# Last-unit weights split between ScalarE and VectorE, setup buffers moved to other pools, schedule tables removed

A Trainium2 kernel in Tile, reviewed for correctness before it was run.

## The reference

~~~python
import numpy as np
import jax
import jax.numpy as jnp
def _softmax(x, axis=-1):
    return jax.nn.softmax(x, axis=axis)
def _gelu(x):
    return jax.nn.gelu(x, approximate=True)
def _silu(x):
    return jax.nn.silu(x)
def _sigmoid(x):
    return jax.nn.sigmoid(x)
def _layernorm(x, axis=-1, eps=1e-5):
    m = jnp.mean(x, axis=axis, keepdims=True)
    v = jnp.var(x, axis=axis, keepdims=True)
    return (x - m) / jnp.sqrt(v + eps)
def _scatter_add(tgt, idx, src, axis=0):
    return tgt.at[idx].add(src)
def _segment_sum(src, seg, n):
    return jax.ops.segment_sum(src, seg, n)
kernel_name = 'mk_adj_preln_d1_adj_64_b566e2'
def setup_inputs(seed: int = 0):
    np.random.seed(seed)
    _w = jnp.asarray
    def _rec_inputs():
        import jax
        import jax.numpy as jnp
        _gk = jax.random.key(seed)
        x = -9.806e-05 + 1 * jax.random.normal(jax.random.fold_in(_gk, 1), (4096, 64), jnp.float32)
        _w = (1.0 + jnp.arange(4096, dtype=jnp.float32)) ** -0.5
        _w = _w / _w.mean()
        _pij = jnp.clip(0.00390625 * _w[:, None] * _w[None, :], 0.0, 1.0)
        _a = jax.random.uniform(jax.random.fold_in(_gk, 2), (4096, 4096)) < _pij
        _af = _a.astype(jnp.float32)
        adj = _af
        return x, adj
    x, adj = _rec_inputs()
    def _L0_gnn_setup():
        import jax, jax.numpy as jnp
        import numpy as np
        N, D_IN, D_OUT = (8192, 64, 64)
        MAX_NEIGH = 100
        DECAY = 0.5
        key = jax.random.key(seed)
        k1, k2, k3, k4 = jax.random.split(key, 4)
        stdv = 1.0 / np.sqrt(D_OUT)
        inputs = {'input': jax.random.normal(k1, (N, D_IN), dtype=jnp.float32), 'adj': jax.random.randint(k2, (N, N), 0, 2).astype(jnp.float32), 'weight': jax.random.uniform(k3, (D_IN, D_OUT), minval=-stdv, maxval=stdv, dtype=jnp.float32), 'bias': jax.random.uniform(k4, (D_OUT,), minval=-stdv, maxval=stdv, dtype=jnp.float32)}
        return inputs
    _L0_gnn_all = _L0_gnn_setup()
    _L0_gnn_in = {k: v for k, v in _L0_gnn_all.items() if k in ('weight', 'bias', )}
    del _L0_gnn_all
    return {
        "x": x,
        "adj": adj,
        "L0_gnn_weight": _L0_gnn_in["weight"],
        "L0_gnn_bias": _L0_gnn_in["bias"],
    }
def reference(x, adj, L0_gnn_weight, L0_gnn_bias):
    import jax
    import jax.numpy as jnp
    def _L0_gnn_ref(input, adj, weight, bias):
        import jax, jax.numpy as jnp
        import numpy as np
        N, D_IN, D_OUT = (8192, 64, 64)
        MAX_NEIGH = 100
        DECAY = 0.5
        support = input @ weight
        mask = (adj != 0).astype(support.dtype)
        rank = jnp.cumsum(mask, axis=1)
        deg = rank[:, -1:]
        k = jnp.minimum(deg, float(MAX_NEIGH))
        pos = rank - (deg - k)
        w = mask * jnp.where(pos > 0, DECAY ** (k - pos), 0.0)
        out = w @ support + bias
        return out
    h = jnp.maximum(_layernorm(x, axis=-1), 0.0)
    x = x + _L0_gnn_ref(h, adj, L0_gnn_weight, L0_gnn_bias)
    return x
~~~

## The kernel before

This version passed the check below.

~~~python
from contextlib import ExitStack
import concourse.bass as bass
import concourse.tile as tile
from concourse import mybir
from concourse.masks import make_identity
from concourse._compat import with_exitstack
F32 = mybir.dt.float32
F32R = mybir.dt.float32r
BF16 = mybir.dt.bfloat16
F16 = mybir.dt.float16
I8 = mybir.dt.int8
I32 = mybir.dt.int32
U32 = mybir.dt.uint32
U8 = mybir.dt.uint8
AF = mybir.ActivationFunctionType
ALU = mybir.AluOpType
AX = mybir.AxisListType
PE_E, DVE_E, ACT_E, POOL_E = (nc_engine for nc_engine in (
    mybir.EngineType.PE, mybir.EngineType.DVE, mybir.EngineType.Activation, mybir.EngineType.Pool))
MAX_NEIGH = 100
EPS = 1e-5
OFF = 104
SUB = 32
UNIT = 2.0 ** -9
LN2 = 0.6931471805599453
@with_exitstack
def kernel_body(
    ctx: ExitStack,
    tc: tile.TileContext,
    x: bass.AP,
    adj: bass.AP,
    weight: bass.AP,
    bias: bass.AP,
    out: bass.AP,
):
    nc = tc.nc
    P = 128
    N, D = x.shape
    B = N // P
    E = 4
    H = 2
    HB = B // H
    CB = HB // E
    RT = N // P
    HT = RT // H
    TG = 4
    W = TG * P
    G = RT // TG
    UNITS = [(g, c * P * E, n) for g in range(G) for c, n in ((4, 4), (0, 4))]
    U = len(UNITS)
    UT = [(u, tt) for u in range(U) for tt in range(TG)]
    NT = len(UT)
    POS = [sum(UNITS[v][2] for v, _ in UT[:n]) // 2 for n in range(NT + 1)]
    NP = 2 * CB
    NA = 8
    NV = 5
    NB = 2
    const = ctx.enter_context(tc.tile_pool(name="const", bufs=1))
    setup = ctx.enter_context(tc.tile_pool(name="setup", bufs=1))
    apool = ctx.enter_context(tc.tile_pool(name="apool", bufs=NA))
    bpool = ctx.enter_context(tc.tile_pool(name="bpool", bufs=6))
    mpool = ctx.enter_context(tc.tile_pool(name="mpool", bufs=3))
    wpool = ctx.enter_context(tc.tile_pool(name="wpool", bufs=NP + 4))
    dpool = ctx.enter_context(tc.tile_pool(name="dpool", bufs=2))
    bhpool = ctx.enter_context(tc.tile_pool(name="bhpool", bufs=3))
    opool = ctx.enter_context(tc.tile_pool(name="opool", bufs=1))
    ps_t = ctx.enter_context(tc.tile_pool(name="ps_t", bufs=NB, space=bass.MemoryType.PSUM))
    ps_v = ctx.enter_context(tc.tile_pool(name="ps_v", bufs=NV, space=bass.MemoryType.PSUM))
    ps_a = ctx.enter_context(tc.tile_pool(name="ps_a", bufs=1, space=bass.MemoryType.PSUM))
    adj_v = adj.rearrange("(r p t) n -> p r t n", r=H, t=HT)
    out_v = out.rearrange("(r p t) d -> p r t d", r=H, t=HT)
    tiles = {}
    xt = apool.tile([P, N // H], F32, tag="a_sb", name="xt")
    xr = const.tile([P, H, HT, D], F32, name="xr")
    xr_v = x.rearrange("(r p t) d -> p r t d", r=H, t=HT)
    def load(n):
        u, tt = UT[n]
        g, c0, cb = UNITS[u]
        t = g * TG + tt
        tiles[n] = apool.tile([P, N // H], F32, tag="a_sb", name="a_sb")
        nc.sync.dma_start(tiles[n][:, :cb * E * P], adj_v[:, t // HT, t % HT, c0:c0 + cb * E * P])
    def fetch(r):
        nc.sync.dma_start(xr[:, r, :, :], xr_v[:, r, :, :])
    w2 = setup.tile([P, H, D], F32, name="w2")
    bias_sb = const.tile([P, 1], F32, name="bias_sb")
    def load_rest():
        nc.sync.dma_start(bias_sb[:D], bias.rearrange("(d o) -> d o", o=1))
    junk = setup.tile([P, W], BF16, name="junk")
    nc.vector.memset(junk, 0.0)
    nc.vector.memset(w2, 0.0)
    nc.vector.memset(bias_sb, 0.0)
    for h in range(H):
        nc.scalar.dma_start(w2[h * D:(h + 1) * D, h, :], weight)
    pi = setup.tile([P, 6], I32, name="pi")
    nc.gpsimd.iota(pi[:, 0:1], pattern=[[0, 1]], base=0, channel_multiplier=1)
    bits = setup.tile([P, 5], I32, name="bits")
    for i, b in enumerate((4, 96, 3, 31, 24)):
        nc.gpsimd.memset(bits[:, i:i + 1], b)
    thr, later, excess = {}, {}, {}
    for cb in sorted({cb for g, c0, cb in UNITS}):
        thr[cb] = setup.tile([P, 4, SUB], F32, name=f"thr{cb}")
        later[cb] = const.tile([P, 2, P], F16, name=f"later{cb}")
        excess[cb] = const.tile([P, 1], F32, name=f"excess{cb}")
        nc.gpsimd.memset(thr[cb], 4096.0)
        nc.gpsimd.iota(thr[cb][:, :, 4:4 + 4 * cb].rearrange("p j (a f c) -> p j a f c", f=2, c=4),
                       pattern=[[1, 4]] + [[32, 2]] * (cb == CB) + [[16, 2], [4, 4]], base=0, channel_multiplier=0,
                       allow_small_or_imprecise_dtypes=True)
        nc.gpsimd.memset(thr[cb][:, :, 0:1], -1.0)
    idx = setup.tile([P, 2, 4, SUB], F32, name="idx")
    nc.gpsimd.iota(idx, pattern=[[8, 2], [1, 4], [0, SUB]], base=4, channel_multiplier=0, allow_small_or_imprecise_dtypes=True)
    base = 257 * OFF + 1088 * (OFF - SUB + 1)
    fours = setup.tile([P, 2, 4], F32, name="fours")
    nc.gpsimd.iota(fours[:, 0, :], pattern=[[1, 4]], base=20, channel_multiplier=0, allow_small_or_imprecise_dtypes=True)
    for i, c in enumerate((1088 * UNIT, 2.0 ** 23 * UNIT, base * UNIT // 1, base * UNIT % 1)):
        nc.gpsimd.memset(fours[:, 1, i:i + 1], c)
    lane = setup.tile([P, 4, SUB], F32, name="lane")
    nc.gpsimd.iota(lane, pattern=[[0, 4], [1, SUB]], base=0, channel_multiplier=0, allow_small_or_imprecise_dtypes=True)
    ident = const.tile([P, P], F32, name="ident")
    make_identity(nc, ident)
    less = setup.tile([P, H, D], F32, name="less")
    nc.vector.memset(less, 0.0)
    ones = setup.tile([P, H], F32, name="ones")
    nc.vector.memset(ones, 0.0)
    for h in range(H):
        nc.vector.memset(ones[h * D:(h + 1) * D, h:h + 1], 1.0)
    for h in range(H):
        q = slice(h * D, (h + 1) * D)
        nc.vector.tensor_scalar(less[q, h, :], ident[q, q], -1.0 / D, None, op0=ALU.add)
    tri = const.tile([P, P], F16, name="tri")
    nc.gpsimd.memset(tri, 1.0)
    nc.gpsimd.affine_select(out=tri, in_=tri, compare_op=ALU.is_gt, fill=0.0, base=0,
                            pattern=[[-1, P]], channel_multiplier=1)
    nc.gpsimd.affine_select(out=tri.rearrange("p (b l) -> p b l", l=SUB), in_=tri.rearrange("p (b l) -> p b l", l=SUB),
                            compare_op=ALU.is_ge, fill=0.0, base=SUB - 1, pattern=[[SUB, 4], [0, SUB]], channel_multiplier=-1)
    nc.gpsimd.affine_select(out=tri, in_=tri, compare_op=ALU.not_equal, fill=-float(OFF), base=0,
                            pattern=[[-1, P]], channel_multiplier=1)
    band = const.tile([P, 2 * SUB - 4], F16, name="band")
    nc.gpsimd.memset(band, 0.0)
    for q in range(4):
        nc.gpsimd.memset(band[q * SUB:(q + 1) * SUB, SUB - 4 + q:SUB - 3 + q], 1.0)
    over = setup.tile([P, 1], F16, name="over")
    nc.gpsimd.memset(over, 136.0)
    floor = const.tile([P, 1], F32, name="floor")
    nc.gpsimd.memset(floor, -38.0 * LN2)
    pf = setup.tile([P, 6], F32, name="pf")
    row = pf[:, 4:5]
    where = const.tile([P, 2, P], F16, name="where")
    one = setup.tile([P, 1], F32, name="one")
    used = setup.tile([P, 2], F32, name="used")
    def order_of(cb):
        sub = setup.tile([P, 2], F32, name=f"sub{cb}")
        nc.vector.scalar_tensor_tensor(sub[:, 0:1], pf[:, 1:2], 8.0 if cb == CB else 2.0, pf[:, 3:4], op0=ALU.mult, op1=ALU.add)
        nc.vector.scalar_tensor_tensor(sub[:, 0:1], pf[:, 2:3], 0.125, sub[:, 0:1], op0=ALU.mult, op1=ALU.add)
        nc.vector.tensor_scalar(sub[:, 1:2], sub[:, 0:1], 16.0, None, op0=ALU.add)
        nc.vector.memset(sub[:1, 0:1], 4000.0)
        for f in range(2):
            nc.vector.tensor_scalar(later[cb][:, f, :], thr[cb].rearrange("p j r -> p (j r)"), sub[:, f:f + 1], used[:, f:f + 1],
                                    op0=ALU.is_lt, op1=ALU.mult)
    def constants(n):
        if n == 0:
            nc.vector.tensor_tensor(pi[:, 1:], pi[:, 0:1].to_broadcast([P, 5]), bits, op=ALU.bitwise_and)
            nc.vector.tensor_copy(pf, pi)
            nc.vector.tensor_scalar(used, pf[:, 5:6].to_broadcast([P, 2]), 8.0, None, op0=ALU.is_equal)
            nc.vector.memset(used[:1, 0:1], 1.0)
            nc.vector.tensor_scalar(one, row, 20.0, -1.0, op0=ALU.is_ge, op1=ALU.mult)
        elif n == 1:
            col = setup.tile([P, 5], F32, name="col")
            nc.vector.scalar_tensor_tensor(col[:, :4], fours[:, 0, :], row, fours[:, 1, :], op0=ALU.is_equal, op1=ALU.mult)
            nc.vector.reduce_sum(col[:, 4:5], col[:, 1:4], axis=AX.X)
            fixed = setup.tile([P, 4, SUB], F32, name="fixed")
            nc.vector.tensor_scalar(fixed, lane, col[:, 0:1], col[:, 4:5], op0=ALU.mult, op1=ALU.add)
            row4 = setup.tile([P, 1], F32, name="row4")
            nc.vector.tensor_scalar(row4, row, -4.0, None, op0=ALU.add)
            pick = setup.tile([P, 2, P], F32, name="pick")
            idx_v = idx.rearrange("p a j l -> p a (j l)")
            nc.vector.tensor_scalar(pick, idx_v, row, 2.0 ** -8, op0=ALU.is_equal, op1=ALU.mult)
            nc.vector.scalar_tensor_tensor(pick, idx_v, row4, pick, op0=ALU.is_equal, op1=ALU.add)
            nc.vector.scalar_tensor_tensor(where, pick, 256 * UNIT,
                                           fixed.rearrange("p j l -> p (j l)").unsqueeze(1).to_broadcast([P, 2, P]),
                                           op0=ALU.mult, op1=ALU.add)
    hr = const.tile([P, B, 2, D], F32R, name="hr")
    xs = setup.tile([P, B, D], F32, name="xs")
    sq = xs.rearrange("p (b s) d -> p b (s d)", s=2)
    rx = setup.tile([P, HB, P], F32, name="rx")
    none = ps_a.tile([P, W], F32, tag="acc", name="none")
    def warm(n):
        for i in range(n):
            nc.tensor.matmul(none, junk[:, :P], junk, start=True, stop=True)
    pxs, sqs, ns = {}, {}, {}
    def turn(h, t0):
        pv = pxs[h, t0] = ps_v.tile([P, P, 4], F32, tag="v", name="px")
        for t in range(4):
            nc.tensor.transpose(pv[:D, :, t], xr[:, h, t0 + t, :], ident)
    def turned(h, t0):
        to = xt.rearrange("d (p t) -> d p t", t=HT)[h * D:(h + 1) * D, :, t0:t0 + 4]
        nc.scalar.activation(to, pxs.pop((h, t0))[:D], AF.Copy)
    def center(n):
        pxs[n] = ps_v.tile([P, W], F32, tag="v", name="pc")
        nc.tensor.matmul(pxs[n], less.rearrange("p h d -> p (h d)"), xt[:, n * W:(n + 1) * W], start=True, stop=True)
    def groups(of, n):
        return of[:, 4 * n:4 * n + 4, :].rearrange("p j (c l) -> p c j l", l=SUB)
    def square(n):
        nc.scalar.activation(groups(sq, n), pxs[n].rearrange("p (c j l) -> p c j l", c=4, j=4), AF.Square, scale=D ** -0.5)
    def relu(n):
        nc.scalar.activation(groups(rx, n), pxs.pop(n).rearrange("p (c j l) -> p c j l", c=4, j=4), AF.Relu)
    def spread(n):
        if n == 0:
            pxs["var"] = ps_v.tile([P, W], F32, tag="v", name="pd")
        for b in range(4 * n, 4 * n + 4):
            nc.tensor.matmul(pxs["var"][:, H * b:H * (b + 1)], sq[:, b, :], ones, start=True, stop=True)
    def root():
        var, ns["y"], ns["t"] = (setup.tile([P, HB, H], F32, name=n) for n in ("var", "y", "t"))
        nc.vector.tensor_scalar(var, pxs.pop("var")[:, :HB * H].rearrange("p (b h) -> p b h", h=H), EPS, 2.0 ** -76, op0=ALU.add, op1=ALU.mult)
        nc.vector.tensor_scalar(ns["y"].bitcast(I32), var.bitcast(I32), 1, None, op0=ALU.logical_shift_right)
        nc.vector.tensor_scalar(ns["y"].bitcast(I32), ns["y"].bitcast(I32), -1.0, 1597463007.0, op0=ALU.mult, op1=ALU.add)
        ns["v"] = var
    def power():
        y, t, v = ns["y"], ns["t"], ns["v"]
        nc.gpsimd.tensor_scalar(v, v, -0.5, None, op0=ALU.mult)
        for i in range(3):
            nc.gpsimd.tensor_tensor(t, y, y, op=ALU.mult)
            nc.gpsimd.tensor_tensor(t, t, v, op=ALU.mult)
            nc.gpsimd.tensor_scalar(t, t, 1.5, None, op0=ALU.add)
            nc.gpsimd.tensor_tensor(y, y, t, op=ALU.mult)
    def support(n):
        pp = pxs["s", n] = ps_v.tile([P, 4, H, D], F32, tag="v", name="pp")
        for b in range(4):
            nc.tensor.matmul(pp[:, b, :, :], rx[:, 4 * n + b, :], w2.rearrange("p h d -> p (h d)"), start=True, stop=True)
    def scale(n):
        nc.vector.tensor_mul(xs.rearrange("p (h b) d -> p b h d", h=H)[:, 4 * n:4 * n + 4, :, :], pxs.pop(("s", n)),
                             ns["y"][:, 4 * n:4 * n + 4, :].unsqueeze(3).to_broadcast([P, 4, H, D]))
    def piece(h, i):
        return slice(h * HB + i * HB // 2, h * HB + (i + 1) * HB // 2)
    def first(h, i):
        nc.scalar.activation(hr[:, piece(h, i), 0, :], xs[:, piece(h, i), :], AF.Copy)
    def second(h, i):
        nc.vector.tensor_sub(hr[:, piece(h, i), 1, :], xs[:, piece(h, i), :], hr[:, piece(h, i), 0, :].bitcast(F32))
    def count(cb):
        r = SUB * cb
        px = pxs["count", cb] = ps_v.tile([P, W], F32, tag="v", name="pn")
        nc.tensor.matmul(px[:, :1], later[cb][:r, 1, :], over[:r], start=True, stop=True)
    def counted(cb):
        nc.vector.tensor_scalar(excess[cb], pxs.pop(("count", cb))[:, :1], one, None, op0=ALU.add)
    masks, words, wts, accs, tots, pts, sums8, behind, vs, signed = {}, {}, {}, {}, {}, {}, {}, {}, {}, (2, 3, 5, 6, 12)
    def convert(n):
        cb = UNITS[UT[n][0]][2]
        m8 = bpool.tile([P, CB * P, E], U8, name="m8")
        m_v, a_v = m8[:, :cb * P, :], tiles.pop(n)[:, :cb * P * E]
        if cb == CB:
            m_v, a_v = m_v.rearrange("p q e -> p e q"), a_v.rearrange("p (e q) -> p e q", e=E)
        else:
            m_v, a_v = m_v.rearrange("p q (a f) -> p a f q", f=2), a_v.rearrange("p (f a q) -> p a f q", f=2, a=2)
        if n in signed:
            nc.scalar.activation(m_v.bitcast(I8), a_v, AF.Sign)
        else:
            nc.vector.tensor_scalar(m_v, a_v, 0.0, 64.0, op0=ALU.not_equal, op1=ALU.add)
        words[n] = m8
    def transpose(n, c0, c1):
        u, tt = UT[n]
        if tt == 0 and c0 == 0:
            masks[u] = mpool.tile([P, CB, W, 2], F16, name="mt")
        if c0 == 0:
            pts[n] = ps_t.tile([P, CB, P], F32, tag="t", name="pt")
        m32 = words[n].rearrange("p q e -> p (q e)").bitcast(F32)
        for c in range(c0, c1):
            nc.tensor.transpose(pts[n][:, c, :], m32[:, c * P:(c + 1) * P], ident)
    def settle(n):
        u, tt = UT[n]
        cb = UNITS[u][2]
        mw = masks[u].rearrange("p c i e -> p c (i e)").bitcast(U32)[:, :cb, tt * P:(tt + 1) * P]
        pt = pts.pop(n).bitcast(U32)[:, :cb, :]
        words.pop(n)
        if n in signed:
            nc.vector.tensor_scalar(mw, pt, 0x01010101, 0x40404040, op0=ALU.bitwise_and, op1=ALU.bitwise_or)
        else:
            nc.vector.tensor_copy(mw, pt)
    def totals(u):
        tot = pts[u, "n"] = ps_t.tile([P, W], F32, tag="t", name="tot")
        for a in range(2):
            for c in range(UNITS[u][2]):
                nc.tensor.matmul(tot[SUB * c:SUB * (c + 1), :], band[:, SUB - 12 - 4 * a:2 * SUB - 12 - 4 * a],
                                 masks[u][:, c, :, a], start=(a == 0), stop=(a == 1), skip_group_check=True)
    def bytes_of(u, f):
        r = SUB * UNITS[u][2]
        if u not in sums8:
            sums8[u] = dpool.tile([P, 2, W], F16, name="sums8")
        return sums8[u][:r, f, :], pts[u, "n"][:r].bitcast(U8).rearrange("p (i f) -> p f i", f=4)[:, 1 + f, :]
    def split(u):
        nc.scalar.activation(*bytes_of(u, 0), AF.Copy)
    def divide(u):
        nc.vector.tensor_copy(*bytes_of(u, 1))
    def halved(u):
        pts.pop((u, "n"))
    def carry(u):
        nc.gpsimd.tensor_copy(sums8[u][:1, 0, :], behind[u - 1][:1, :])
    def suffix(u):
        cb = UNITS[u][2]
        r = SUB * cb
        sums = sums8.pop(u)
        px = pts[u, "s"] = ps_t.tile([P, W], F32, tag="t", name="ps")
        for f in range(2):
            nc.tensor.matmul(px, later[cb][:r, f, :], sums[:r, f, :], start=(f == 0), stop=(f == 1))
    def clamp(u):
        behind[u] = bhpool.tile([P, W], F16, name="behind")
        nc.vector.tensor_scalar(behind[u], pts.pop((u, "s")), excess[UNITS[u][2]], float(MAX_NEIGH), op0=ALU.subtract, op1=ALU.min)
    def place(u, a):
        for j in range(4):
            v = vs[u, 4 * a + j] = ps_v.tile([P, W], F32, tag="v", name="v")
            q = slice(SUB * j, SUB * (j + 1))
            nc.tensor.matmul(v, where[q, a, :], behind[u][q, :], start=True, stop=False, skip_group_check=True)
        for c in range(4):
            for j in range(4):
                q = slice(SUB * j, SUB * (j + 1))
                m = masks[u][q, c, :, a] if UNITS[u][2] == CB else masks[u][q, c % 2, :, c // 2]
                nc.tensor.matmul(vs[u, 4 * a + j][SUB * c:SUB * (c + 1), :], tri[q, q], m, start=False, stop=True,
                                 skip_group_check=True)
    def weigh(u, k):
        wts[u, k] = wpool.tile([P, 2, W], F32R, name="wk")
        nc.scalar.activation(wts[u, k], vs.pop((u, k)).bitcast(U8).rearrange("p (i f) -> p f i", f=4)[:, :2, :], AF.Exp, scale=-LN2, bias=floor)
    def block(u, k):
        return UNITS[u][1] // P + k // 4 * 8 + k % 4
    def aggregate(u, k):
        g, c0, cb = UNITS[u]
        if k == 0 and c0 + cb * E * P == N:
            accs[g] = ps_a.tile([P, W], F32, tag="acc", name="acc")
        wk = wts.pop((u, k))
        for s in range(2):
            nc.tensor.matmul(accs[g], hr[:, block(u, k) + 4 * s, :, :].rearrange("p s d -> p (s d)"), wk[:, s, :],
                             start=(k == s == 0 and c0 + cb * E * P == N), stop=(c0 == 0 and (k, s) == (2 * cb - 1, 1)))
    sums = {}
    def drain(g, part=None):
        w = W if part is None else W // 2
        sums[g, part] = opool.tile([P, w if part == 1 else W], F32, name="acc_part" if part == 1 else "acc_sb")
        r = slice((part or 0) * w, (part or 0) * w + w)
        if part == 1:
            nc.vector.tensor_scalar(sums[g, part], accs[g][:, r], bias_sb, None, op0=ALU.add)
        else:
            nc.scalar.activation(sums[g, part][:, :w], accs[g][:, r], AF.Identity, bias=bias_sb)
    def turn_back(g, part=None):
        if ("o", g) not in pts:
            pts["o", g] = ps_t.tile([P, TG, 2, D], F32, tag="t", name="po")
        n = TG if part is None else TG // 2
        for tt in range(n):
            nc.tensor.transpose(pts["o", g][:, (part or 0) * n + tt, :, :].rearrange("p s d -> p (s d)"),
                                sums[g, part][:, tt * P:(tt + 1) * P], ident)
    def finish(g, part=None):
        r = slice(0, TG) if part is None else slice(part * TG // 2, (part + 1) * TG // 2)
        t = slice(g * TG % HT + r.start, g * TG % HT + r.stop)
        o = xr[:, g * TG // HT, t, :]
        nc.vector.tensor_add(o, pts["o", g][:, r, 0, :], o)
        nc.vector.tensor_add(o, pts["o", g][:, r, 1, :], o)
        if part is not None:
            (nc.sync if part else nc.scalar).dma_start(out_v[:, g * TG // HT, t, :], o)
    def store(r):
        n = HT - TG if r else HT
        nc.sync.dma_start(out_v[:, r, :n, :], xr[:, r, :n, :])
    shift = {"aggregate": 56.5, "carry": -33, "center": -22.5, "clamp": -3, "constants": 17.5, "convert": 38.5, "drain": -32.5,
             "finish": -27, "first": -5.5, "order_of": -3, "place": 1, "power": -38.5, "relu": 13, "root": 21, "scale": 32.5,
             "second": 66, "settle": -19.5, "split": -26, "spread": -11.5, "square": 8.5, "suffix": 15.5, "support": 28.5,
             "totals": -2.5, "transpose": 1, "turn": 15, "turn_back": 55, "turned": 13.5, "weigh": 17.5}
    own = {
           "aggregate": {(0, 0): 6, (0, 1): 10, (0, 2): -1, (0, 4): -11, (0, 5): 21, (0, 6): -8, (0, 7): -1, (1, 0): -1, (1, 1): -1, (1, 3): 7, (1, 4): -8, (1, 5): -1},
           "carry": {(1,): -20}, "center": {(0,): 26, (1,): 62, (2,): 2, (3,): 1}, "clamp": {(0,): -2, (1,): 8, (2,): -1},
           "constants": {(0,): 5, (1,): -2},
           "convert": {(10,): -1, (11,): -16, (12,): -10, (13,): 12, (14,): -15, (15,): 12, (2,): 20, (3,): -8, (4,): -31, (7,): -6, (8,): -7, (9,): 2},
           "count": {(2,): 1, (4,): -10}, "counted": {(2,): -18, (4,): -19},
           "first": {(0, 0): -2, (0, 1): 19, (1, 0): -2, (1, 1): -9}, "order_of": {(2,): 4},
           "place": {(1, 0): 2, (1, 1): -8, (2, 0): 16}, "relu": {(0,): 24, (1,): 1, (3,): 2}, "root": {(): -17},
           "scale": {(1,): 12, (2,): 1, (3,): -5}, "second": {(0, 0): -2, (0, 1): -12, (1, 0): -5},
           "settle": {(0,): 5, (1,): -8, (10,): 5, (11,): 15, (12,): 4, (13,): 1, (14,): 21, (2,): -5, (3,): -8, (4,): 8, (5,): -4, (6,): -1, (7,): 24, (8,): 5, (9,): -2},
           "split": {(1,): 6, (2,): 2}, "spread": {(0,): -5, (1,): 1, (2,): 4, (3,): 1}, "square": {(0,): 2, (1,): 10, (2,): 4},
           "suffix": {(0,): -8, (1,): 20}, "support": {(0,): 5, (2,): -3, (3,): 8}, "totals": {(0,): 14, (1,): -8},
           "transpose": {(0, 2, 4): 4, (1, 0, 2): -3, (1, 2, 4): -6, (10, 0, 2): -7, (10, 2, 4): -6, (11, 0, 2): 16, (11, 2, 4): 5, (12, 0, 2): 8, (12, 2, 4): -5, (13, 0, 2): 8, (13, 2, 4): 4, (14, 0, 2): -1, (14, 2, 4): -8, (2, 0, 2): -11, (3, 0, 2): -2, (3, 2, 4): -4, (4, 0, 2): 26, (4, 2, 4): 19, (5, 0, 2): 6, (5, 2, 4): -3, (6, 0, 2): 4, (6, 2, 4): 14, (7, 0, 2): 14, (7, 2, 4): -1, (8, 0, 2): 4, (9, 2, 4): -6},
           "turn": {(0, 0): -2, (0, 12): 5, (0, 4): 5, (0, 8): 16, (1, 0): -10, (1, 12): -9, (1, 4): -8, (1, 8): 6},
           "turned": {(0, 12): 12, (0, 4): -4, (1, 0): 4, (1, 12): 16, (1, 8): 8},
           "weigh": {(0, 0): 11, (0, 1): -2, (0, 2): -4, (0, 3): -1, (0, 4): 8, (0, 6): 3, (0, 7): -1, (1, 0): -6, (1, 2): -18, (1, 3): 8, (1, 4): 4, (1, 6): -8}}
    tasks, kinds = {}, {}
    def task(f, args, engine, rank, hold, lag, needs, pool=None):
        kind = engine, f.__name__
        rank += shift.get(f.__name__, 0) + own.get(f.__name__, {}).get(args, 0)
        tasks[f.__name__, *args] = f, args, engine, rank, hold, lag, needs, pool
        kinds.setdefault(kind, []).append((f.__name__, *args))
    PE, DVE, ACT, POOL, SP = range(5)
    for r in range(H):
        task(fetch, (r,), SP, 0.5, 0, 0, [])
    for n in range(NT):
        slot = ("center", 3) if n == NA - 1 else ("convert", n - NA) if n >= NA else None
        task(load, (n,), SP, n, 0, 0, [slot])
    task(load_rest, (), SP, NA, 0, 0, [("load", NA - 1)])
    for h in (0, 1):
        for t0 in range(0, HT, 4):
            task(turn, (h, t0), PE, -16, 430, 680, [("fetch", h)], ("v", ("turned", h, t0)))
            task(turned, (h, t0), ACT, -16, 480, 640, [("turn", h, t0)])
    for n in range(4):
        task(center, (n,), PE, -11, 860, 1060, [("turned", 1, HT - 4)], ("v", ("relu", n)))
        task(square, (n,), ACT, -16, 490, 640, [("center", n)])
        task(relu, (n,), ACT, -15, 490, 640, [("square", n)])
    supports = [2, 3, 0, 1] if UNITS[0][2] < CB else [0, 1, 2, 3]
    for n in range(4):
        task(spread, (n,), PE, -14, 850, 1050, [("square", n)], None if n else ("v", ("root",)))
    for i, n in enumerate(supports):
        task(support, (n,), PE, -3.5, 890, 1090, [("relu", n)], ("v", ("scale", n)))
        task(scale, (n,), DVE, -20 + 2 * i, 610, 730, [("support", n), ("power",)])
    task(root, (), DVE, -13, 480, 600, [("spread", 3)])
    task(power, (), POOL, -13, 2600, 2700, [("root",)])
    task(constants, (0,), DVE, -20, 800, 850, [])
    task(constants, (1,), DVE, -14, 1700, 1750, [])
    for cb in sorted({cb for g, c0, cb in UNITS}, key=lambda cb: cb != UNITS[0][2]):
        task(order_of, (cb,), DVE, -20, 1000, 1050, [("constants", 0)])
        task(count, (cb,), PE, -9, 120, 300, [("order_of", cb)], ("v", ("counted", cb)))
        task(counted, (cb,), DVE, -9, 160, 250, [("count", cb)])
    pieces = sorted(range(4), key=lambda i: next(u for u, (g, c0, cb) in enumerate(UNITS) if c0 // P <= 8 * i < c0 // P + 4 * cb))
    for n, i in enumerate(pieces):
        task(first, (i // 2, i % 2), ACT, 1 + 4 * n, 520, 650, [("scale", i % 2 * 2 + 1), ("support", supports[-1])])
        task(second, (i // 2, i % 2), DVE, -2 + 4 * n, 610, 740, [("first", i // 2, i % 2)])
    for n, (u, tt) in enumerate(UT):
        at, cb = POS[n], UNITS[u][2]
        full, on_act = cb == CB, n in signed
        task(convert, (n,), ACT if on_act else DVE, at - 17, (2370 if full else 1250) if on_act else 1280 if full else 680,
             (2550 if full else 1430) if on_act else 1450 if full else 850, [("load", n)], ("b", ("transpose", n, cb - 2, cb)))
        for c in range(0, cb, 2):
            task(transpose, (n, c, c + 2), PE, at - 13 + c // 2, 220, 450,
                 [("convert", n)] + ([("place", u - 3, UNITS[u - 3][2] // 2 - 1)] if u > 2 else []), None if c else ("t", ("settle", n)))
        task(settle, (n,), DVE, at - 18, 610 if full else 340, 730 if full else 460, [("transpose", n, cb - 2, cb)])
    for u, (g, c0, cb) in enumerate(UNITS):
        at, full, head = POS[u * TG], cb == CB, c0 + cb * E * P == N
        task(totals, (u,), PE, at - 3, 660 if full else 560, 880 if full else 780, [("settle", u * TG + tt) for tt in range(TG)], ("t", ("halved", u)))
        task(split, (u,), ACT, at - 2.5, 560, 690, [("totals", u)])
        task(divide, (u,), DVE, at - 2.5, 600, 720, [("totals", u)])
        task(halved, (u,), POOL, at - 40, 0, 0, [("split", u), ("divide", u)])
        if not head:
            task(carry, (u,), POOL, at - 2.5, 750, 850, [("split", u), ("clamp", u - 1)])
        task(suffix, (u,), PE, at - 3.5, 450, 670, [("split" if head else "carry", u), ("divide", u)], ("t", ("clamp", u)))
        task(clamp, (u,), DVE, at - 6, 640, 760, [("suffix", u), ("counted", cb)])
        for k in range(2 * cb):
            due = at + k
            if k % 4 == 0:
                task(place, (u, k // 4), PE, due, 800, 920, [("clamp", u), ("constants", 1)], ("v", *(("weigh", u, k + j) for j in range(4))))
            task(weigh, (u, k), ACT, due + 2.5, 1000, 1130, [("place", u, k // 4)], ("w", ("aggregate", u, k)))
            piece_of = block(u, k) // (HB // 2)
            task(aggregate, (u, k), PE, due + 14, 480, 720, [("weigh", u, k), ("second", piece_of // 2, piece_of % 2)] +
                 ([("drain", g - 1)] if g and head and k == 0 else []))
        if c0 == 0:
            at = POS[(u + 1) * TG]
            if u < U - 1:
                task(drain, (g,), ACT, at, 560, 620, [("aggregate", u, 2 * cb - 1)] + ([("turn_back", g - 1)] if g else []))
                task(turn_back, (g,), PE, at + 5, 440, 660, [("drain", g)], ("t", ("finish", g)))
                task(finish, (g,), DVE, at + 2, 820, 880, [("turn_back", g)])
            else:
                for part in range(2):
                    task(drain, (g, part), DVE if part else ACT, at, 300, 350, [("aggregate", u, 2 * cb - 1)])
                    task(turn_back, (g, part), PE, at + 5, 220, 440, [("drain", g, part)])
                    task(finish, (g, part), DVE, at + 5, 400, 460, [("turn_back", g, part)])
    for r in range(H):
        task(store, (r,), SP, 1000, 0, 0, [("finish", (r + 1) * G // H - 1 - r), ("load", NT - 1)])
    places = {"v": NV, "t": NB, "b": 6, "w": NP + 4}
    ready = {None: 0}
    free = [1200, 3400, 4000, 5500, 800]
    wait = 400, 250, 250, 60, 0
    landed, taken, order = 0, {p: [] for p in places}, []
    while kinds:
        heads = []
        for kind, keys in kinds.items():
            f, args, engine, rank, hold, lag, needs, pool = tasks[keys[0]]
            if pool:
                needs = needs + (taken[pool[0]] + list(pool[1:]))[:-places[pool[0]]][-len(pool) + 1:]
            if all(r in ready for r in needs):
                heads.append((max([free[engine]] + [ready[r] for r in needs]), rank, engine, kind))
        soon, _, engine, _ = min(heads)
        _, at, kind = min((rank, at, kind) for at, rank, e, kind in heads if e == engine and at <= soon + wait[engine])
        key = kinds[kind].pop(0)
        if not kinds[kind]:
            del kinds[kind]
        f, args, _, _, hold, lag, _, pool = tasks[key]
        if pool:
            taken[pool[0]] += pool[1:]
        if f in (load, fetch):
            lag = max(landed - at, 2450) + (1280 if f is fetch else 620 * UNITS[UT[args[0]][0]][2])
            lag += 1400 if key == ("load", 6) else 0
            landed = at + lag
        ready[key] = at + lag + 60
        free[engine] = at + hold
        order.append((at, len(order), f, args))
    end = 1200
    for at, _, f, args in sorted(order, key=lambda o: o[:2]):
        if f in (turn, spread, support, count, transpose, totals, suffix, place, aggregate):
            if end is not None and at - end > 700:
                warm(int(at - end) // 430)
            end = None if f is aggregate or end is None else at + tasks[f.__name__, *args][4]
        f(*args)
    last = {}
    for i in nc.cur_bb.bb.instructions:
        if i.engine in (PE_E, DVE_E, ACT_E, POOL_E):
            if i.engine in last:
                tc.add_manual_dep(i, last[i.engine], mybir.DependencyInfo(
                    mybir.DependencyClass.NoSync, mybir.DependencyReason.DATA), reason="program order")
            last[i.engine] = i.name
_INS = ['x', 'adj', 'L0_gnn_weight', 'L0_gnn_bias']
_OUTS = [((4096, 64), 'float32')]
def kernel(**inputs):
    import numpy as _np
    import concourse.bacc as _bacc
    import concourse.tile as _tile
    from concourse import mybir as _mybir
    from concourse.bass_utils import run_bass_kernel_spmd as _run
    nc = _bacc.Bacc("TRN2", target_bir_lowering=False, num_devices=1)
    arrays, args = {}, []
    for name in _INS:
        a = _np.ascontiguousarray(inputs[name])
        arrays[f"in_{name}_dram"] = a
        args.append(nc.dram_tensor(f"in_{name}_dram", a.shape, _mybir.dt.from_np(a.dtype), kind="ExternalInput").ap())
    for i, (shape, dtype) in enumerate(_OUTS):
        dt = _mybir.dt.from_np(_np.dtype(dtype))
        args.append(nc.dram_tensor(f"out_{i}_dram", shape, dt, kind="ExternalOutput").ap())
    with _tile.TileContext(nc) as tc:
        kernel_body(tc, *args)
    r = _run(nc, [arrays], core_ids=[0])
    got = tuple(r.results[0][f"out_{i}_dram"] for i in range(len(_OUTS)))
    return got[0]
~~~

## The change

The change shortens the tail by taking two of the last unit's eight weight blocks off ScalarE. VectorE builds these powers of two directly from the PSUM code bytes, as exponent bits (`encode`, then `cut`), and GpSimd prepares copies of `hr` scaled by 2^-11 to match the different exponent bias. To let loads start earlier, `xt` borrows a mask slot and the variance bank borrows the accumulator's bank. The hand-tuned `shift` and `own` rank tables are dropped in favour of new wait windows and a new choice of tiles converted on ScalarE.

~~~diff
--- before.py
+++ after.py
@@ -51,8 +51,9 @@
     UT = [(u, tt) for u in range(U) for tt in range(TG)]
     NT = len(UT)
     POS = [sum(UNITS[v][2] for v, _ in UT[:n]) // 2 for n in range(NT + 1)]
     NP = 2 * CB
+    QUICK = (U - 1, 0), (U - 1, 4)
     NA = 8
     NV = 5
     NB = 2
     const = ctx.enter_context(tc.tile_pool(name="const", bufs=1))
@@ -69,9 +70,9 @@
     ps_a = ctx.enter_context(tc.tile_pool(name="ps_a", bufs=1, space=bass.MemoryType.PSUM))
     adj_v = adj.rearrange("(r p t) n -> p r t n", r=H, t=HT)
     out_v = out.rearrange("(r p t) d -> p r t d", r=H, t=HT)
     tiles = {}
-    xt = apool.tile([P, N // H], F32, tag="a_sb", name="xt")
+    xt = mpool.tile([P, CB, W, 2], F16, name="mt").rearrange("p c i e -> p (c i e)").bitcast(F32)
     xr = const.tile([P, H, HT, D], F32, name="xr")
     xr_v = x.rearrange("(r p t) d -> p r t d", r=H, t=HT)
     def load(n):
         u, tt = UT[n]
@@ -181,8 +182,9 @@
     hr = const.tile([P, B, 2, D], F32R, name="hr")
     xs = setup.tile([P, B, D], F32, name="xs")
     sq = xs.rearrange("p (b s) d -> p b (s d)", s=2)
     rx = setup.tile([P, HB, P], F32, name="rx")
+    low = {uk: const.tile([P, 2, 2, D], F32R, name=f"low{i}") for i, uk in enumerate(QUICK)}
     none = ps_a.tile([P, W], F32, tag="acc", name="none")
     def warm(n):
         for i in range(n):
             nc.tensor.matmul(none, junk[:, :P], junk, start=True, stop=True)
@@ -204,9 +206,9 @@
     def relu(n):
         nc.scalar.activation(groups(rx, n), pxs.pop(n).rearrange("p (c j l) -> p c j l", c=4, j=4), AF.Relu)
     def spread(n):
         if n == 0:
-            pxs["var"] = ps_v.tile([P, W], F32, tag="v", name="pd")
+            pxs["var"] = ps_a.tile([P, W], F32, tag="acc", name="pd")
         for b in range(4 * n, 4 * n + 4):
             nc.tensor.matmul(pxs["var"][:, H * b:H * (b + 1)], sq[:, b, :], ones, start=True, stop=True)
     def root():
         var, ns["y"], ns["t"] = (setup.tile([P, HB, H], F32, name=n) for n in ("var", "y", "t"))
@@ -240,9 +242,9 @@
         px = pxs["count", cb] = ps_v.tile([P, W], F32, tag="v", name="pn")
         nc.tensor.matmul(px[:, :1], later[cb][:r, 1, :], over[:r], start=True, stop=True)
     def counted(cb):
         nc.vector.tensor_scalar(excess[cb], pxs.pop(("count", cb))[:, :1], one, None, op0=ALU.add)
-    masks, words, wts, accs, tots, pts, sums8, behind, vs, signed = {}, {}, {}, {}, {}, {}, {}, {}, {}, (2, 3, 5, 6, 12)
+    codes, masks, words, wts, accs, tots, pts, sums8, behind, vs, signed = {}, {}, {}, {}, {}, {}, {}, {}, {}, {}, (4, 5)
     def convert(n):
         cb = UNITS[UT[n][0]][2]
         m8 = bpool.tile([P, CB * P, E], U8, name="m8")
         m_v, a_v = m8[:, :cb * P, :], tiles.pop(n)[:, :cb * P * E]
@@ -316,17 +318,28 @@
                                  skip_group_check=True)
     def weigh(u, k):
         wts[u, k] = wpool.tile([P, 2, W], F32R, name="wk")
         nc.scalar.activation(wts[u, k], vs.pop((u, k)).bitcast(U8).rearrange("p (i f) -> p f i", f=4)[:, :2, :], AF.Exp, scale=-LN2, bias=floor)
+    def encode(u, k):
+        codes[u, k] = apool.tile([P, N // H], F32, tag="a_sb", name="code").bitcast(I32)[:, :2 * W].rearrange("p (f i) -> p f i", f=2)
+        nc.vector.tensor_scalar(codes[u, k], vs.pop((u, k)).bitcast(U8).rearrange("p (i f) -> p f i", f=4)[:, :2, :],
+                                -2.0 ** 23, 100 * 2.0 ** 23, op0=ALU.mult, op1=ALU.add)
+    def cut(u, k):
+        wts[u, k] = wpool.tile([P, 2, W], F32R, name="wk")
+        nc.vector.tensor_scalar(wts[u, k], codes.pop((u, k)).bitcast(F32), 0.0, None, op0=ALU.max)
+    def lower(u, k):
+        for s in range(2):
+            nc.gpsimd.tensor_scalar(low[u, k][:, s, :, :], hr[:, block(u, k) + 4 * s, :, :].bitcast(F32), 2.0 ** -11, None, op0=ALU.mult)
     def block(u, k):
         return UNITS[u][1] // P + k // 4 * 8 + k % 4
     def aggregate(u, k):
         g, c0, cb = UNITS[u]
         if k == 0 and c0 + cb * E * P == N:
             accs[g] = ps_a.tile([P, W], F32, tag="acc", name="acc")
         wk = wts.pop((u, k))
         for s in range(2):
-            nc.tensor.matmul(accs[g], hr[:, block(u, k) + 4 * s, :, :].rearrange("p s d -> p (s d)"), wk[:, s, :],
+            parts = low[u, k][:, s, :, :] if (u, k) in QUICK else hr[:, block(u, k) + 4 * s, :, :]
+            nc.tensor.matmul(accs[g], parts.rearrange("p s d -> p (s d)"), wk[:, s, :],
                              start=(k == s == 0 and c0 + cb * E * P == N), stop=(c0 == 0 and (k, s) == (2 * cb - 1, 1)))
     sums = {}
     def drain(g, part=None):
         w = W if part is None else W // 2
@@ -353,39 +366,18 @@
             (nc.sync if part else nc.scalar).dma_start(out_v[:, g * TG // HT, t, :], o)
     def store(r):
         n = HT - TG if r else HT
         nc.sync.dma_start(out_v[:, r, :n, :], xr[:, r, :n, :])
-    shift = {"aggregate": 56.5, "carry": -33, "center": -22.5, "clamp": -3, "constants": 17.5, "convert": 38.5, "drain": -32.5,
-             "finish": -27, "first": -5.5, "order_of": -3, "place": 1, "power": -38.5, "relu": 13, "root": 21, "scale": 32.5,
-             "second": 66, "settle": -19.5, "split": -26, "spread": -11.5, "square": 8.5, "suffix": 15.5, "support": 28.5,
-             "totals": -2.5, "transpose": 1, "turn": 15, "turn_back": 55, "turned": 13.5, "weigh": 17.5}
-    own = {
-           "aggregate": {(0, 0): 6, (0, 1): 10, (0, 2): -1, (0, 4): -11, (0, 5): 21, (0, 6): -8, (0, 7): -1, (1, 0): -1, (1, 1): -1, (1, 3): 7, (1, 4): -8, (1, 5): -1},
-           "carry": {(1,): -20}, "center": {(0,): 26, (1,): 62, (2,): 2, (3,): 1}, "clamp": {(0,): -2, (1,): 8, (2,): -1},
-           "constants": {(0,): 5, (1,): -2},
-           "convert": {(10,): -1, (11,): -16, (12,): -10, (13,): 12, (14,): -15, (15,): 12, (2,): 20, (3,): -8, (4,): -31, (7,): -6, (8,): -7, (9,): 2},
-           "count": {(2,): 1, (4,): -10}, "counted": {(2,): -18, (4,): -19},
-           "first": {(0, 0): -2, (0, 1): 19, (1, 0): -2, (1, 1): -9}, "order_of": {(2,): 4},
-           "place": {(1, 0): 2, (1, 1): -8, (2, 0): 16}, "relu": {(0,): 24, (1,): 1, (3,): 2}, "root": {(): -17},
-           "scale": {(1,): 12, (2,): 1, (3,): -5}, "second": {(0, 0): -2, (0, 1): -12, (1, 0): -5},
-           "settle": {(0,): 5, (1,): -8, (10,): 5, (11,): 15, (12,): 4, (13,): 1, (14,): 21, (2,): -5, (3,): -8, (4,): 8, (5,): -4, (6,): -1, (7,): 24, (8,): 5, (9,): -2},
-           "split": {(1,): 6, (2,): 2}, "spread": {(0,): -5, (1,): 1, (2,): 4, (3,): 1}, "square": {(0,): 2, (1,): 10, (2,): 4},
-           "suffix": {(0,): -8, (1,): 20}, "support": {(0,): 5, (2,): -3, (3,): 8}, "totals": {(0,): 14, (1,): -8},
-           "transpose": {(0, 2, 4): 4, (1, 0, 2): -3, (1, 2, 4): -6, (10, 0, 2): -7, (10, 2, 4): -6, (11, 0, 2): 16, (11, 2, 4): 5, (12, 0, 2): 8, (12, 2, 4): -5, (13, 0, 2): 8, (13, 2, 4): 4, (14, 0, 2): -1, (14, 2, 4): -8, (2, 0, 2): -11, (3, 0, 2): -2, (3, 2, 4): -4, (4, 0, 2): 26, (4, 2, 4): 19, (5, 0, 2): 6, (5, 2, 4): -3, (6, 0, 2): 4, (6, 2, 4): 14, (7, 0, 2): 14, (7, 2, 4): -1, (8, 0, 2): 4, (9, 2, 4): -6},
-           "turn": {(0, 0): -2, (0, 12): 5, (0, 4): 5, (0, 8): 16, (1, 0): -10, (1, 12): -9, (1, 4): -8, (1, 8): 6},
-           "turned": {(0, 12): 12, (0, 4): -4, (1, 0): 4, (1, 12): 16, (1, 8): 8},
-           "weigh": {(0, 0): 11, (0, 1): -2, (0, 2): -4, (0, 3): -1, (0, 4): 8, (0, 6): 3, (0, 7): -1, (1, 0): -6, (1, 2): -18, (1, 3): 8, (1, 4): 4, (1, 6): -8}}
-    tasks, kinds = {}, {}
+    tasks, kinds, rounds = {}, {}, {}
     def task(f, args, engine, rank, hold, lag, needs, pool=None):
         kind = engine, f.__name__
-        rank += shift.get(f.__name__, 0) + own.get(f.__name__, {}).get(args, 0)
         tasks[f.__name__, *args] = f, args, engine, rank, hold, lag, needs, pool
         kinds.setdefault(kind, []).append((f.__name__, *args))
     PE, DVE, ACT, POOL, SP = range(5)
     for r in range(H):
-        task(fetch, (r,), SP, 0.5, 0, 0, [])
+        task(fetch, (r,), SP, -1, 0, 0, [])
     for n in range(NT):
-        slot = ("center", 3) if n == NA - 1 else ("convert", n - NA) if n >= NA else None
+        slot = ("convert", n - NA) if n >= NA else None
         task(load, (n,), SP, n, 0, 0, [slot])
     task(load_rest, (), SP, NA, 0, 0, [("load", NA - 1)])
     for h in (0, 1):
         for t0 in range(0, HT, 4):
@@ -396,11 +388,11 @@
         task(square, (n,), ACT, -16, 490, 640, [("center", n)])
         task(relu, (n,), ACT, -15, 490, 640, [("square", n)])
     supports = [2, 3, 0, 1] if UNITS[0][2] < CB else [0, 1, 2, 3]
     for n in range(4):
-        task(spread, (n,), PE, -14, 850, 1050, [("square", n)], None if n else ("v", ("root",)))
+        task(spread, (n,), PE, -14, 850, 1050, [("square", n)])
     for i, n in enumerate(supports):
-        task(support, (n,), PE, -3.5, 890, 1090, [("relu", n)], ("v", ("scale", n)))
+        task(support, (n,), PE, -3.5, 890, 1090, [("relu", n), ("power",)], ("v", ("scale", n)))
         task(scale, (n,), DVE, -20 + 2 * i, 610, 730, [("support", n), ("power",)])
     task(root, (), DVE, -13, 480, 600, [("spread", 3)])
     task(power, (), POOL, -13, 2600, 2700, [("root",)])
     task(constants, (0,), DVE, -20, 800, 850, [])
@@ -419,9 +411,9 @@
         task(convert, (n,), ACT if on_act else DVE, at - 17, (2370 if full else 1250) if on_act else 1280 if full else 680,
              (2550 if full else 1430) if on_act else 1450 if full else 850, [("load", n)], ("b", ("transpose", n, cb - 2, cb)))
         for c in range(0, cb, 2):
             task(transpose, (n, c, c + 2), PE, at - 13 + c // 2, 220, 450,
-                 [("convert", n)] + ([("place", u - 3, UNITS[u - 3][2] // 2 - 1)] if u > 2 else []), None if c else ("t", ("settle", n)))
+                 [("convert", n)] + ([("place", u - 3, UNITS[u - 3][2] // 2 - 1)] if u > 2 else [("center", 3)] if u == 2 else []), None if c else ("t", ("settle", n)))
         task(settle, (n,), DVE, at - 18, 610 if full else 340, 730 if full else 460, [("transpose", n, cb - 2, cb)])
     for u, (g, c0, cb) in enumerate(UNITS):
         at, full, head = POS[u * TG], cb == CB, c0 + cb * E * P == N
         task(totals, (u,), PE, at - 3, 660 if full else 560, 880 if full else 780, [("settle", u * TG + tt) for tt in range(TG)], ("t", ("halved", u)))
@@ -434,12 +426,19 @@
         task(clamp, (u,), DVE, at - 6, 640, 760, [("suffix", u), ("counted", cb)])
         for k in range(2 * cb):
             due = at + k
             if k % 4 == 0:
-                task(place, (u, k // 4), PE, due, 800, 920, [("clamp", u), ("constants", 1)], ("v", *(("weigh", u, k + j) for j in range(4))))
-            task(weigh, (u, k), ACT, due + 2.5, 1000, 1130, [("place", u, k // 4)], ("w", ("aggregate", u, k)))
+                task(place, (u, k // 4), PE, due, 800, 920, [("clamp", u), ("constants", 1)], ("v", *(("encode" if (u, k + j) in QUICK else "weigh", u, k + j) for j in range(4))))
+            weighs = "weigh"
             piece_of = block(u, k) // (HB // 2)
-            task(aggregate, (u, k), PE, due + 14, 480, 720, [("weigh", u, k), ("second", piece_of // 2, piece_of % 2)] +
+            if (u, k) in QUICK:
+                weighs = "cut"
+                task(encode, (u, k), DVE, due - 8, 1150, 1270, [("place", u, k // 4), ("convert", NT - 2)])
+                task(cut, (u, k), DVE, due - 8, 650, 770, [("encode", u, k)], ("w", ("aggregate", u, k)))
+                task(lower, (u, k), POOL, due - 8, 1200, 1300, [("second", piece_of // 2, piece_of % 2)])
+            else:
+                task(weigh, (u, k), ACT, due + 2.5, 1000, 1130, [("place", u, k // 4)], ("w", ("aggregate", u, k)))
+            task(aggregate, (u, k), PE, due + 14, 480, 720, [(weighs, u, k), ("lower", u, k) if (u, k) in QUICK else None, ("second", piece_of // 2, piece_of % 2)] +
                  ([("drain", g - 1)] if g and head and k == 0 else []))
         if c0 == 0:
             at = POS[(u + 1) * TG]
             if u < U - 1:
@@ -455,9 +454,9 @@
         task(store, (r,), SP, 1000, 0, 0, [("finish", (r + 1) * G // H - 1 - r), ("load", NT - 1)])
     places = {"v": NV, "t": NB, "b": 6, "w": NP + 4}
     ready = {None: 0}
     free = [1200, 3400, 4000, 5500, 800]
-    wait = 400, 250, 250, 60, 0
+    wait = 60, 150, 600, 60, 0
     landed, taken, order = 0, {p: [] for p in places}, []
     while kinds:
         heads = []
         for kind, keys in kinds.items():
@@ -485,9 +484,9 @@
     for at, _, f, args in sorted(order, key=lambda o: o[:2]):
         if f in (turn, spread, support, count, transpose, totals, suffix, place, aggregate):
             if end is not None and at - end > 700:
                 warm(int(at - end) // 430)
-            end = None if f is aggregate or end is None else at + tasks[f.__name__, *args][4]
+            end = None if f is spread or end is None else at + tasks[f.__name__, *args][4]
         f(*args)
     last = {}
     for i in nc.cur_bb.bb.instructions:
         if i.engine in (PE_E, DVE_E, ACT_E, POOL_E):
~~~

## The check

The check is the build for the chip, then a run in the instruction-level simulator with its race detector on. The run must end, and the outputs must be finite and agree with the reference within bounds. The ways it can end:

A. it passes
B. a data race: two accesses to the same memory (SBUF, PSUM or DRAM) that nothing orders, a PSUM bank conflict among them
C. a semaphore race: a wait that different increments can meet, or an increment or clear that is not ordered with a wait and can change what the wait sees
D. deadlock or hang: instructions wait on each other for ever, whether the build finds the cycle, the simulator stops, or the run times out
E. NaN or inf turns up in an output or on the way
F. wrong values: finite, but they differ from the reference by more than the check allows
G. a read of memory that was never written or still holds another tile's data, or an access out of bounds
H. the build refuses the kernel: no space, an operand or instruction that the hardware rules do not allow, or a check of the builder such as low-precision accumulation
I. the chip stops the program with an error

## The review, before the run

**Weight numerics: safe.** `encode` computes (100 − code)·2^23, which fp32 holds exactly and which stays within int32 for any byte. Read as fp32 this is 2^(−27−code). `lower` supplies 2^-11, so the product matches `weigh`'s 2^(−38−code).

Codes above 100 give negative floats, and `cut` turns them into 0. Only code 101 would read as −inf. Non-neighbours start at 104, and unit 15 holds rows 2060 and up, whose expected degree is about 11 or less, so 101 does not occur.

**Operands: mostly safe.** `cut` writes F32R on VectorE, as `second` already does. VectorE already reads U8 from PSUM in `divide`. Integer output from fp32 arithmetic is already used in `root`. F32R output from GpSimd in `lower` is new and a small risk.

**`acc` bank (bufs=1): safe.** Its users are `none`, then `pd`, then the `acc` tiles. A warm-up matmul after `pd`'s first write would deadlock. `end = None if f is spread or end is None` stops all warming at the first spread. `root` precedes the first aggregate through power, scale, first and second.

**`mt` slots (3): safe.** The order is xt, masks[0], masks[1], masks[2]. The new `("center", 3)` need on unit 2's transposes covers reuse of xt's slot. From masks[3] on, the place(u−3) need covers the rest. The F16 tile is 4096 × 2 B, so its F32 view has the 2048 columns `turned` and `center` use.

**`a_sb` slots (8): safe.** The two `code` tiles are the 65th and 66th of the tag. They replace loads 56 and 57, converted long before, and `encode` follows place(15), hence convert(63).

**`v` and `w` slots: safe.** The place entry names `encode` as the releaser for quick blocks. `w` is now taken on two engines, so emission order may differ slightly from `taken`. Unit 15 has indices 120–127 and 12 slots, so it needs only aggregates 108–115, all of units 13 and 14.

**Ordering: safe.** hr→low→matmul and codes→cut→matmul go through tiles whose dependencies are tracked. Engine order is still chained at the end.

**SBUF space: least trusted.** Every pool stays open for the whole kernel. Bytes per partition, with small tiles padded to 32 B:
- apool 8×8192 = 65536
- bpool 6×2048 = 12288
- mpool 3×8192 = 24576
- wpool 12×4096 = 49152
- dpool 4096, bhpool 3072, opool 2048+1024 = 3072
- Subtotal: 161792

const before the change:
- xr 8192 and hr 16384
- later4, ident and where: 512 each
- tri 256 and band 128
- bias_sb, excess4 and floor: 32 each
- Total: 26592

setup:
- xs and rx: 8192 each
- junk, idx and pick: 1024 each
- w2, thr4, lane, less and fixed: 512 each
- var, y and t: 128 each
- eleven small tiles: 32 each
- Total: 22752

The old version therefore uses 211136 B, or 206.19 KiB. The SBUF page of the Trainium skill gives 224 KiB active less 16 KiB descriptor scratch, about 208 KiB usable (212992 B). That left about 1.8 KiB.

The only new footprint is `low = {uk: const.tile([P, 2, 2, D], F32R, name=f"low{i}") ...}`. Each tile is 2·2·64·4 = 1024 B, and the distinct names give each its own slot, so it adds 2048 B. The total becomes 213184 B, or 208.19 KiB, which is 192 B over.

Moving `xt` to `mt`, and putting `code` in `a_sb`, saves nothing, because those slots existed already. Without padding the sum is 212894 B, under the limit by 98 B, and any constants the builder keeps in SBUF would eat into that. The doubt is only the exact limit and padding. On the stated figures the allocation does not fit.

Chances: A 0.33, B 0.02, C 0.01, D 0.06, E 0.02, F 0.03, G 0.02, H 0.50, I 0.01.

Forecast: H

## The result

The version was refused by the build.

~~~text
ValueError: Not enough space for pool "opool" with 3 kb per partition, max_allocated=0 in MemoryType.SB. There was 2.65625 kb per partition left
  Pool allocated at kernel.py:67
  line 515, in kernel: kernel_body(tc, *args)
~~~

## The repair

A later version passed the same check. Against the failing version:

~~~diff
--- before.py
+++ after.py
@@ -86,7 +86,7 @@
     bias_sb = const.tile([P, 1], F32, name="bias_sb")
     def load_rest():
         nc.sync.dma_start(bias_sb[:D], bias.rearrange("(d o) -> d o", o=1))
-    junk = setup.tile([P, W], BF16, name="junk")
+    junk = setup.tile([P, 2 * P], BF16, name="junk")
     nc.vector.memset(junk, 0.0)
     nc.vector.memset(w2, 0.0)
     nc.vector.memset(bias_sb, 0.0)
@@ -187,7 +187,7 @@
     none = ps_a.tile([P, W], F32, tag="acc", name="none")
     def warm(n):
         for i in range(n):
-            nc.tensor.matmul(none, junk[:, :P], junk, start=True, stop=True)
+            nc.tensor.matmul(none[:, :2 * P], junk[:, :P], junk, start=True, stop=True)
     pxs, sqs, ns = {}, {}, {}
     def turn(h, t0):
         pv = pxs[h, t0] = ps_v.tile([P, P, 4], F32, tag="v", name="px")
@@ -484,7 +484,7 @@
     for at, _, f, args in sorted(order, key=lambda o: o[:2]):
         if f in (turn, spread, support, count, transpose, totals, suffix, place, aggregate):
             if end is not None and at - end > 700:
-                warm(int(at - end) // 430)
+                warm(int(at - end) // 215)
             end = None if f is spread or end is None else at + tasks[f.__name__, *args][4]
         f(*args)
     last = {}
~~~

## Which parts matter

Each of these was run through the same check:

- only the part of the repair at lines 89 to 89 (from `junk = setup.tile([P, W], BF16, name="junk")`) of the failing version: was refused by the build ("AssertionError: matmul output free dimension mismatch: expected 256 (rhs free dimension), but got 512 /   line 515, in kernel: kernel_body(tc, *args) /   line 487, in kernel_body: warm(int(at - end) // 430)")
- only the part of the repair at lines 190 to 190 (from `nc.tensor.matmul(none, junk[:, :P], junk, start=True, stop=True)`) of the failing version: was refused by the build ("AssertionError: matmul output free dimension mismatch: expected 512 (rhs free dimension), but got 256 /   line 515, in kernel: kernel_body(tc, *args) /   line 487, in kernel_body: warm(int(at - end) // 430)")
- only the part of the repair at lines 487 to 487 (from `warm(int(at - end) // 430)`) of the failing version: was refused by the build, as before
- the repair without its part at lines 89 to 89 (from `junk = setup.tile([P, W], BF16, name="junk")`) of the failing version: was refused by the build ("AssertionError: matmul output free dimension mismatch: expected 512 (rhs free dimension), but got 256 /   line 515, in kernel: kernel_body(tc, *args) /   line 487, in kernel_body: warm(int(at - end) // 215)")
- the repair without its part at lines 190 to 190 (from `nc.tensor.matmul(none, junk[:, :P], junk, start=True, stop=True)`) of the failing version: was refused by the build ("AssertionError: matmul output free dimension mismatch: expected 256 (rhs free dimension), but got 512 /   line 515, in kernel: kernel_body(tc, *args) /   line 487, in kernel_body: warm(int(at - end) // 215)")
- the repair without its part at lines 487 to 487 (from `warm(int(at - end) // 430)`) of the failing version: passed the check

## Why

**The fault.** The kernel asks for more SBUF per partition than there is. Every pool is entered on the same `ctx` and stays open for the whole kernel, so the pool sizes add up.

The one line that enlarges a pool is `low = {uk: const.tile([P, 2, 2, D], F32R, name=f"low{i}") ...}`. `QUICK` has two entries, so there are two tiles, `low0` and `low1`. Each takes 2·2·64·4 = 1024 B per partition, and their different names keep them from sharing a slot in `const`. The pool grows by 2048 B.

**The message.** `opool` holds one `acc_sb` of 512 fp32 (2048 B) and one `acc_part` of 256 fp32 (1024 B). That is the "3 kb per partition" in the error. The builder had 2.65625 kb left, or 2720 B, so the request was 352 B too large.

`opool` did not grow. It is the last SBUF pool in the code and the one named when space ran out. Without the two `low` tiles, 4768 B would have been left and `opool` would have fitted with 1696 B over. That agrees with the earlier version passing.

**Changes that add no space.** `xt` now takes a slot of `mpool`, and the `code` tiles take slots of tag `a_sb`. Both counts of slots (3 and 8) and the slot size of 8192 B are as before. `pd` is in PSUM. The removed `shift` and `own` tables, the new ranks and the new `wait` values allocate nothing. With about 1.8 KiB free before the change by the hand count, a shortage of 352 B also leaves no room for an unnoticed extra 8 KiB slot.

**The repair.**
- `junk = setup.tile([P, 2 * P], BF16, name="junk")` shrinks `junk` from 1024 B to 512 B. That frees 512 B against the 352 B needed, so `opool` would find 3232 B and fit with 160 B to spare. This line removes the fault.
- `nc.tensor.matmul(none[:, :2 * P], junk[:, :P], junk, ...)` must go with it. The moving operand now has 256 columns, and the builder requires the output to match. Each of these two lines alone was refused with "matmul output free dimension mismatch".
- `warm(int(at - end) // 215)` has nothing to do with the refusal. Alone it left the refusal as it was, and the repair without it passed. It about doubles the number of warm-up matmuls now that each is half as wide.

The run with only the matmul line changed still had the large `junk`, yet it failed on the shape first. So operand shapes are checked before the space error is raised.

This is a cure, not a silenced check: real bytes are given back. No result depends on them. `junk` only feeds warm-up matmuls into `none`, and nothing in the code reads `none`.

**Not settled.** The message gives the bytes left, not the total limit or what each pool received. A hand count puts the demand at 213184 B, which is 192 B over 208 KiB, while the builder found 352 B. The other 160 B may be builder constants, padding or a slightly lower limit. Dropping `low` instead of shrinking `junk` was not run.

## On a chip

Nothing reaches a chip, because the build stops before a program exists. The limit behind the refusal appears to be the size of the SBUF less a reserve: the Trainium skill's SBUF page gives 224 KiB of active memory per partition, of which 16 KiB is kept for DMA descriptors. What would happen if the tiles were placed past that limit is not run.

## The review in hindsight

The review forecast H and named the cause. The deciding step was adding up every pool of the passing version, "That left about 1.8 KiB", and setting that against the new tiles: "so it adds 2048 B". It also saw that the moved buffers free nothing: "Moving `xt` to `mt`, and putting `code` in `a_sb`, saves nothing".

The predicted shortage was slightly low. It predicted 192 B over, and the builder was 352 B short, so the earlier version had 1696 B spare rather than 1856 B. The review had left room for this by naming padding and builder constants as the doubt. In this case the 160 B lay on the side that strengthens the forecast.

It did not say which pool the message would name. The name fits the code: `opool` is the last SBUF pool opened, although the growth is in `const`.

## What to carry to other kernels

When a change adds tiles to pools that stay open for the whole kernel, add up the bytes per partition of all pools and compare the growth with the space that was left. Moving a buffer into a slot of another pool frees nothing while the first pool keeps the number and size of its slots. The pool named in a space error can be the last one opened rather than the one that grew, so look for the new tiles elsewhere. When shrinking a matmul operand to win space, change the output slice with it, since the builder checks that the two free sizes agree.
